# A change to a kernel

A Trainium2 kernel in raw Bass. Each change is traced through the code before it is run; then its result is given, and at the end why.

## The inputs

From the reference program:

~~~python
kernel_name = 'mk_gnn_ffn_d1_gnn_r8_297c6f'
~~~

The reference program's inputs, by name, type and shape:

~~~text
x: float32 [12500, 256]
src: int32 [200000]
dst: int32 [200000]
edge_weight: float32 [200000]
L0_gnn_weight: float32 [256, 256]
L0_gnn_b: float32 [256]
L0_ffn_gamma: float32 [256]
L0_ffn_beta: float32 [256]
L0_ffn_Wr: float32 [256, 8]
L0_ffn_br: float32 [8]
L0_ffn_W1: float32 [8, 256, 512]
L0_ffn_b1: float32 [8, 512]
L0_ffn_W2: float32 [8, 512, 256]
L0_ffn_b2: float32 [8, 256]
~~~

## The kernel

This version passes the check below. Parts that the changes do not touch are left out, as marked.

~~~python
from contextlib import ExitStack
import concourse.bass as bass
from concourse import mybir
F32 = mybir.dt.float32
I32 = mybir.dt.int32
U32 = mybir.dt.uint32
BF16 = mybir.dt.bfloat16
F16 = mybir.dt.float16
ALU = mybir.AluOpType
ACT = mybir.ActivationFunctionType
AX_X = mybir.AxisListType.X
P = 128
NODES, D = 12500, 256
EDGES = 200000
EXPERTS, HID = 8, 512
EPS = 1e-5
NT = -(-NODES // P)
TAIL = NODES - (NT - 1) * P
KD, KH = D // P, HID // P
# ... lines 20 to 24 left out
BINS = NT + 1
# ... lines 26 to 29 left out
SLOTT = STEPS * PER
NSLOT = SLOTT * P
FAR = 1 << 20
BEYOND = float(1 << 25)
EROWS = 2 * P
NE = (2 * NODES + EXPERTS * (EROWS - 1)) // EROWS
NE += NE % 2
FILLS = 16
ECAP = (-(-NODES // EROWS) + 1) * EROWS
ZERO_AT = EXPERTS * ECAP
LANES = 7
# ... lines 41 to 46 stand in the diff
    return i * len(steps) + steps.index(name) + 1
def rounds(eng, n, body):
    body(0)
    with eng.Fori(1, n - 1) as i:
        body(i)
    body(n - 1)
def is_first(i):
    return isinstance(i, int) and i == 0
def is_last(i, n):
    return isinstance(i, int) and i == n - 1
# ... lines 57 to 59 left out
POS = ("int", "row", "col", "addr", "rec")
RT_DVE = ("stats", "aggr", "rstd", "scaled", "xn")
# ... lines 62 to 77 stand in the diff
        def sem(name):
            return ctx.enter_context(nc.semaphore(name))
        def sem2(name):
            return [sem(f"{name}{i}") for i in range(2)]
        acc = sb("acc", [P, NT, D])
        flat = acc[:, :, :].rearrange("p t d -> p (t d)")
        wsize = EXPERTS * KD * HID // 2
        w1h, w1l = (flat[:, k * wsize:(k + 1) * wsize].bitcast(F16)
                    .rearrange("p (e k n) -> p e k n", e=EXPERTS, k=KD) for k in range(2))
        w2h, w2l = (flat[:, k * wsize:(k + 1) * wsize].bitcast(F16)
# ... lines 88 to 96 stand in the diff
        src_sb, dst_sb = (flat[:, k * COLS:(k + 1) * COLS].bitcast(I32) for k in range(2))
        ew_sb = flat[:, 2 * COLS:3 * COLS]
        ramp_i = flat[:, 3 * COLS:3 * COLS + SLOTT].bitcast(I32)
        late = recs_f.rearrange("p t w -> p (t w)")
        y_rt = late[:, 0:2 * LANES * D].rearrange("p (b s n) -> p b s n", b=2, s=LANES)
        xnT_rt = late[:, 2 * LANES * D:3 * LANES * D].rearrange("p (s n) -> p s n", s=LANES)
        stats_at = 3 * LANES * D
        mv_x1 = late[:, stats_at:stats_at + 2 * NT].rearrange("p (t w) -> p t w", w=2)
        std_x1, rstd_x1, shift_x1 = (late[:, stats_at + k * NT:stats_at + (k + 1) * NT] for k in range(2, 5))
        ended = late[0:1, stats_at:stats_at + NE * EXPERTS].rearrange("p (j e) -> p j e", e=EXPERTS)
        ex_xT = late[:, 0:4 * EROWS].bitcast(F16).rearrange("p (s n) -> p s n", s=2)
        ex_hh, ex_hl = (late[:, 4 * EROWS * (1 + k):4 * EROWS * (2 + k)].bitcast(F16)
                        .rearrange("p (s n) -> p s n", s=2) for k in range(2))
        fill = sb("fill", [P, SLOTT // FILLS, 4], I32)
# ... lines 111 to 117 stand in the diff
        onesf = sb("onesf", [P, P])
        ident = sb("ident", [P, P])
        ident16 = sb("ident16", [P, P], F16)
# ... lines 121 to 128 left out
        work = sb("work", [P, 4 * KD * HID])
        one_hots = BINS * PER // 2
        hot = work[:, 0:2 * one_hots].bitcast(BF16).rearrange("p (s b c) -> p s b c", s=2, b=BINS)
# ... lines 132 to 143 stand in the diff
        bintile_i = sb("bintile_i", [P, BINS], I32)
        bintile = sb("bintile", [P, BINS])
# ... lines 146 to 169 left out
        em8 = sb("em8", [P, EXPERTS])
        b1_rows = sb("b1_rows", [EXPERTS * KH, P])
        b1T = sb("b1T", [P, EXPERTS * KH])
        logits = sb("logits", [P, LANES, EXPERTS])
# ... lines 174 to 192 stand in the diff
        etile = sb("etile", [P, EXPERTS])
        eend = sb("eend", [P, EXPERTS])
# ... lines 195 to 202 stand in the diff
        def counts(b):
            return bank[b][:, 0:NG].rearrange("p (b c) -> p b c", c=GRP)
        def hot_of(sub, gidx):
            return hot[:, sub, :, GRP * gidx:GRP * gidx + GRP]
        s_src, s_edge, s_par = sem("s_src"), sem("s_edge"), sem("s_par")
# ... lines 208 to 213 stand in the diff
        s_mid, s_base, s_based, s_colT, s_ends, s_tbl = (sem(n) for n in (
            "s_mid", "s_base", "s_based", "s_colT", "s_ends", "s_tbl"))
        s_rank, s_read, s_count, s_red, s_pos = (sem(n) for n in (
            "s_rank", "s_read", "s_count", "s_red", "s_pos"))
        s_scat = sem2("s_scat")
        s_xin, s_ln_dve, s_ln_act, s_ln_pe, s_hst = (sem2(n) for n in (
            "s_xin", "s_ln_dve", "s_ln_act", "s_ln_pe", "s_hst"))
        s_recin = sem2("s_recin")
        s_row = [sem(f"s_row{k}") for k in range(PER)]
        s_pick, s_sum, s_acc = sem("s_pick"), sem("s_sum"), sem("s_acc")
        s_rt_dve, s_rt_act, s_rtT_pe, s_rtT_act, s_lg_pe, s_x1st = (sem(n) for n in (
# ... lines 225 to 240 stand in the diff
            eng.sem_inc(s_held[which], 1)
        def loads(eng, ap, top):
            return nc.values_load_multi_w_load_instructions(
                ap, engines=(eng.engine,), min_val=0, max_val=top, skip_runtime_bounds_check_because="a table of the program's own")[1]
# ... lines 245 to 250 left out
        def _(sp):
# ... lines 252 to 264 left out
            sp.wait_ge(s_zero, 2)
            part = SLOTT // FILLS
            grid = edges_sorted.rearrange("(p t) w -> p t w", p=P)
# ... lines 268 to 274 stand in the diff
                    n = TAIL if is_last(i, NP_) and sub else P
                    if not is_first(i):
                        sp.wait_ge(s_ln_dve[sub], done(LN_DVE, "norm", i - 1))
                    sp.dma_start(xin[0:n, sub, :], x_rows[bass.ds(t * P, n), :]).then_inc(s_xin[sub], 16)
                for sub in range(2):
                    t = 2 * i + sub
                    sp.wait_ge(s_ln_act[sub], done(LN_ACT, "h", i))
                    sp.dma_start(h_rows[bass.ds(t * P, P), :], h_out[:, sub, :]).then_inc(s_hst[sub], 16)
# ... lines 283 to 285 left out
            def sorted_step(i):
                for sub in range(2):
                    step = 2 * i + sub
                    if not is_first(i):
                        sp.wait_ge(s_sum, PER * (step - 1))
# ... lines 291 to 312 stand in the diff
                             .rearrange("p a h d -> p (a h) d")).then_inc(s_exin[sub], 16)
            for sub in range(2):
                load_rows(0, sub)
            def expert_step(i):
# ... lines 317 to 346 stand in the diff
            g.iota(ramp_i, [[1, SLOTT]], base=0, channel_multiplier=0).then_inc(s_const, 1)
            g.iota(numbers[:, :, :], [[1, BINS], [0, PER]], base=0, channel_multiplier=0,
                   allow_small_or_imprecise_dtypes=True).then_inc(s_numbers, 1)
# ... lines 350 to 354 left out
            g.affine_select(out=tri[:, :], in_=tri[:, :], compare_op=ALU.is_gt, fill=0.0, base=0,
                            pattern=[[1, P]], channel_multiplier=-1).then_inc(s_const, 1)
            g.affine_select(out=rest[:, :], in_=rest[:, :], compare_op=ALU.is_ge, fill=0.0, base=0,
                            pattern=[[-1, P]], channel_multiplier=1).then_inc(s_const, 1)
            g.affine_select(out=ident[:, :], in_=ident[:, :], compare_op=ALU.not_equal, fill=1.0, base=0,
# ... lines 360 to 366 stand in the diff
                    held(pool, "pool", s_pos, done(POS, "rec", 2 * i + sub))
                    for k in range(PER):
                        pool.indirect_dma_start(
                            out=edges_sorted[:, :],
                            out_offset=bass.IndirectOffsetOnAxis(ap=addr[:, sub, k:k + 1], axis=0),
                            in_=rec_out[:, sub, k, :], in_offset=None,
                            bounds_check=NSLOT - 1, oob_is_err=False).then_inc(s_scat[sub], 16)
            rounds(pool, NP_, scatter_step)
            pool.wait_ge(s_cleared, 2)
            for sub in range(2):
                pool.wait_ge(s_hst[sub], 16 * NP_)
            def gather_step(i):
                for sub in range(2):
                    step = 2 * i + sub
                    held(pool, "pool", s_recin[sub], 16 * (i + 1))
                    for k in range(PER):
                        if k % 4 == 0 and not (is_first(i) and sub == 0):
                            held(pool, "pool", s_sum, PER * step - PER + k + 4)
                        pool.indirect_dma_start(
                            out=rows[:, k, :], out_offset=None, in_=h_rows[:, :],
                            in_offset=bass.IndirectOffsetOnAxis(ap=rec_in[:, sub, k, 0:1], axis=0),
                            bounds_check=NODES - 1, oob_is_err=False).then_inc(s_row[k], 16)
            rounds(pool, STEPS // 2, gather_step)
            def dispatch_turns(i):
# ... lines 391 to 397 stand in the diff
                            pool.indirect_dma_start(
                                out=expert_in[:, :],
                                out_offset=bass.IndirectOffsetOnAxis(ap=slot_st[0:n, b, c, k:k + 1], axis=0),
# ... lines 401 to 419 stand in the diff
            pe.wait_ge(s_made, 7)
            pe.wait_ge(s_const, 9)
            def hist_step(i):
                for sub in range(2):
                    pe.wait_ge(s_hot, 2 * i + sub + 1)
                    for gidx in range(GRPS):
                        last = mm(counts(gidx % 2), ones[:, :], hot_of(sub, gidx),
                                  start=is_first(i) and sub == 0 and gidx < 2,
                                  stop=is_last(i, NP_) and sub == 1 and gidx >= GRPS - 2, skip_group_check=True)
                    last.then_inc(s_hist, 1)
            rounds(pe, NP_, hist_step)
            pe.wait_ge(s_ends, 1)
            mm(bank[2][0:NT, 0:1], binend[0:1, 0:NT], onesf[0:1, 0:1], start=True, stop=True).then_inc(s_colT, 1)
# ... lines 433 to 436 left out
            pe.wait_ge(s_past, 1)
# ... lines 438 to 442 left out
            def rank(t, sub, gidx):
                if gidx == 0:
                    pe.wait_ge(s_hot, t + (NT + 1))
# ... lines 446 to 451 left out
            def ln_T(i, sub):
                pe.wait_ge(s_ln_dve[sub], done(LN_DVE, "norm", i))
                for k in range(KD):
                    last = nc.tensor.transpose(bank[2 + sub][:, k * P:(k + 1) * P],
                                               normed[:, sub, k * P:(k + 1) * P], ident[:, :])
                last.then_inc(s_ln_pe[sub], 1)
            def ln_h(i, sub):
                pe.wait_ge(s_ln_act[sub], done(LN_ACT, "nT", i))
                for k in range(KD):
                    last = mm(bank[4 + sub][:, 0:D], normedT[:, sub, k * P:(k + 1) * P], gw_sb[:, k, :],
# ... lines 462 to 542 left out
            def expert_step(i):
                exp = loads(pe, tile_expert[0:1, bass.ds(2 * i, 2)], EXPERTS - 1)
                for sub in range(2):
                    xT = ex_xT[:, sub, :].rearrange("p (w k n) -> p w k n", w=2, k=KD)
                    pe.wait_ge(s_exT_act[sub], i + 1)
                    for c in range(KH):
                        for k in range(KD):
                            w = [t[:, bass.ds(exp[sub], 1), k, c * P:(c + 1) * P].rearrange("p a n -> p (a n)")
                                 for t in (w1h, w1l)]
                            last = pairs_mm(bank[4 * sub + 1 + c // 2][:, c % 2 * EROWS:(c % 2 + 1) * EROWS],
# ... lines 553 to 557 left out
                for sub in range(2):
                    pe.wait_ge(s_ex_dve[sub], done(EX_DVE, "low_b", i))
                    for h in range(2):
                        for c in range(KH):
# ... lines 562 to 564 left out
                            last = pairs_mm(bank[4 * sub + 3][:, h * D:(h + 1) * D],
# ... lines 566 to 570 left out
        def _(act):
# ... lines 572 to 615 left out
            def y_of(turn, b):
                for k in range(LANES):
                    at = LANES * turn + k
# ... lines 619 to 624 stand in the diff
                    turn = 2 * i + b
                    act.wait_ge(s_rt_dve, done(RT_DVE, "aggr", turn))
                    a.activation(std_rt[:, :], mv_rt[:, :, 1], ACT.Sqrt, bias=eps[:, 0:1]).then_inc(s_rt_act, 1)
                    if not (is_last(i, TURNS // 2) and b):
# ... lines 629 to 634 stand in the diff
                    a.copy(pairs[:, b, :, 0:D], y_rt[:, b]).then_inc(s_rt_act, 1)
                    for k in range(0, LANES, 2):
                        n = min(2, LANES - k)
                        act.wait_ge(s_rtT_pe, lane_banks * turn + k // 2 + 1)
                        a.copy(xnT_rt[:, k:k + n, :],
# ... lines 640 to 655 stand in the diff
            def take_xT(i):
                for sub in range(2):
                    act.wait_ge(s_exT_pe[sub], i + 1)
                    a.copy(ex_xT[:, sub, :], bank[4 * sub][:, :].bitcast(F16)).then_inc(s_exT_act[sub], 1)
            take_xT(0)
            def expert_step(i):
                exp = loads(act, tile_expert[0:1, bass.ds(2 * i, 2)], EXPERTS - 1)
                for sub in range(2):
                    for half in range(2):
                        held(act, "act", s_ex_pe[sub], done(EX_PE, ("up_a", "up_b")[half], i))
                        for c in range(2 * half, 2 * half + 2):
                            last = a.activation(ex_h[:, sub, c * EROWS:(c + 1) * EROWS],
# ... lines 668 to 670 left out
                        last.then_inc(s_ex_act[sub], 1)
# ... lines 672 to 675 left out
        def _(dve):
            v = nc.vector
            link_count = [0]
            def link(ins, s=s_mid):
                link_count[0] += 1
                ins.then_inc(s, 1)
                dve.wait_ge(s, link_count[0])
            v.memset(src_sb[:, :], NT * P).then_inc(s_made, 1)
# ... lines 684 to 688 left out
            v.memset(xin[:, :, :], 0.0).then_inc(s_made, 1)
            v.memset(chosen[:, :, :], 0.0)
# ... lines 691 to 696 stand in the diff
            link(v.tensor_scalar(ramp_i[:, 0:COLS], src_sb[:, :], 7, None, ALU.arith_shift_right))
# ... lines 698 to 705 left out
            link(v.tensor_scalar(em8[:, :], ramp[:, 0:EXPERTS], float(EXPERTS), None, ALU.subtract))
            dve.wait_ge(s_const, 9)
            link(v.tensor_copy(ident16[:, :], ident[:, :]))
            v.sem_inc(s_cleared, 1)
            dve.wait_ge(s_par, 16 * 6)
            dve.wait_ge(s_numbers, 1)
            def one_hot(t, sub):
                cols = bins16[:, bass.ds(PER * t, PER)].unsqueeze(1).broadcast_to([P, BINS, PER])
                v.tensor_tensor(hot[:, sub, :, :], numbers[:, :, :], cols, ALU.is_equal).then_inc(s_hot, 1)
            def hist_step(i):
                for sub in range(2):
                    if not is_first(i):
# ... lines 718 to 720 left out
            dve.wait_ge(s_hist, NT)
# ... lines 722 to 738 left out
            v.tensor_scalar(past[0:NT, :], ramp[0:NT, :], endcol[0:NT, 0:1], None, ALU.is_ge).then_inc(s_past, 1)
            quarter = SLOTT // 4
            for q in range(4):
                dve.wait_ge(s_tbl, 4)
                v.tensor_scalar(tile_bin[0:1, q * quarter:(q + 1) * quarter], bank[3 + q][0:1, 0:quarter],
                                float(NT - 1), None, ALU.min).then_inc(s_tbl, 1)
# ... lines 745 to 823 left out
            def stats_turn(i):
                for k in range(LANES):
                    last = v.bn_stats(stats_rt[:, k, :], acc[:, bass.ds(LANES * i + k, 1), :]
                                      .rearrange("p a d -> p (a d)"))
                last.then_inc(s_stats, 1)
                held(dve, "dve", s_stats, 3 * i + 1)
                for k in range(LANES):
                    last = v.bn_aggr(mv_rt[:, k, :], stats_rt[:, k, :])
                last.then_inc(s_stats, 1)
                dve.wait_ge(s_stats, 3 * i + 2)
                v.tensor_copy(mv_x1[:, bass.ds(LANES * i, LANES), :], mv_rt[:, :, :]).then_inc(s_stats, 1)
            rounds(dve, TURNS, stats_turn)
            dve.wait_ge(s_stats, 3 * TURNS)
# ... lines 837 to 840 left out
            v.scalar_tensor_tensor(out=shift_x1[:, :], in0=mv_x1[:, :, 0], scalar=-1.0, in1=rstd_x1[:, :],
                                   op0=ALU.mult, op1=ALU.mult).then_inc(s_scale, 1)
            def over_experts(ap):
                return ap.unsqueeze(2).broadcast_to([P, LANES, EXPERTS])
            def over_lanes(ap):
                return ap.unsqueeze(1).broadcast_to([P, LANES, EXPERTS])
            def low_parts(turn, b):
                dve.wait_ge(s_rt_act, done(RT_ACT, "high", turn))
                v.tensor_tensor(pairs[:, b, :, D:HL], y_rt[:, b], pairs[:, b, :, 0:D], ALU.subtract).then_inc(s_low, 1)
            def top_two(turn, last_turn):
                def top(name, ins):
                    ins.then_inc(s_top, 1)
                    dve.wait_ge(s_top, done(TOP, name, turn))
                def largest(c, values):
                    n = c + 1
# ... lines 856 to 863 stand in the diff
                    logits[:, :, :], bank[4][:, 0:LANES * EXPERTS].rearrange("p (t e) -> p t e", e=EXPERTS),
                    over_lanes(br_sb[:, :]), ALU.add))
# ... lines 866 to 869 left out
                if last_turn:
                    v.tensor_scalar(hots[:, :, LANES - 1, :], hots[:, :, LANES - 1, :], valid[:, 0:1], None,
# ... lines 872 to 880 stand in the diff
                    dve.wait_ge(s_place, done(PLACE, name, turn))
                dve.wait_ge(s_prefix, turn + 1)
                counted = bank[5][:, 0:(LANES + 1) * EXPERTS].rearrange("p (t e) -> p t e", e=EXPERTS)
                place("slot", v.tensor_tensor(slot[:, :, :], counted[:, 0:LANES, :], over_lanes(taken[:, :]), ALU.add))
                v.tensor_tensor(taken[:, :], taken[:, :], counted[:, LANES, :], ALU.add).then_inc(s_place, 1)
                place("own", v.tensor_tensor(own[:, :, :, :], hots[:, :, :, :],
                                             slot[:, :, :].unsqueeze(1).broadcast_to([P, 2, LANES, EXPERTS]), ALU.mult))
                place("sum", v.tensor_reduce(own_slot[:, :, :], own[:, :, :, :], AX_X, ALU.add))
# ... lines 889 to 895 stand in the diff
                    v.scalar_tensor_tensor(out=low[:, e].rearrange("p k n -> p (k n)"), in0=w_in[:, e % 2, n, :],
                                           scalar=WSCALE, in1=high[:, e].rearrange("p k n -> p (k n)"),
                                           op0=ALU.mult, op1=ALU.subtract).then_inc(s_wlow, 1)
            def router_turns(i):
                for b in range(2):
                    turn = 2 * i + b
                    first_turn = is_first(i) and b == 0
                    def lanes(one):
                        for k in range(LANES):
                            last = one(k)
                        last.then_inc(s_rt_dve, 1)
                    def stats_of(k):
                        dve.wait_ge(s_y, LANES * turn + k + 1)
# ... lines 909 to 915 left out
                    dve.wait_ge(s_rt_act, done(RT_ACT, "std", turn))
                    v.reciprocal(rstd_rt[:, :], std_rt[:, :]).then_inc(s_rt_dve, 1)
                    dve.wait_ge(s_rt_dve, done(RT_DVE, "rstd", turn))
# ... lines 919 to 921 left out
                    dve.wait_ge(s_rt_dve, done(RT_DVE, "scaled", turn))
# ... lines 923 to 940 left out
            router_turns(TURNS // 2 - 1)
            low_parts(TURNS - 1, 1)
            for e in range(2, 4):
# ... lines 944 to 950 stand in the diff
            link(v.tensor_scalar(count[:, :], count[:, :], float(EROWS - 1), None, ALU.add))
# ... lines 952 to 962 left out
            link(v.tensor_reduce(tile_sum[:, :], ended, AX_X, ALU.add))
            link(v.tensor_tensor(tile_sum[:, :], tile_sum[:, :], steps, ALU.add))
            link(v.tensor_scalar(tile_block[:, :], tile_sum[:, :], float(ZERO_AT // EROWS), None, ALU.min))
# ... lines 966 to 989 stand in the diff
                        dve.wait_ge(s_ex_act[sub], done(EX_ACT, ("gelu_a", "gelu_b")[half], i))
                        v.tensor_copy(ex_hh[:, sub, part], ex_h[:, sub, part]).then_inc(s_ex_dve[sub], 1)
                        dve.wait_ge(s_ex_dve[sub], done(EX_DVE, ("high_a", "high_b")[half], i))
                        v.tensor_tensor(ex_hl[:, sub, part], ex_h[:, sub, part], ex_hh[:, sub, part],
# ... lines 994 to 1032 stand in the diff
    import numpy as _np
    import concourse.bacc as _bacc
# ... lines 1035 to 1046 left out
~~~

## The check

Each version is built for the chip and then run in the instruction-level simulator with its race detector on. The run must end, and the outputs must be finite and agree with the reference within bounds. A version can fail by a data race, a semaphore race, a deadlock, NaN or inf, wrong values, a read of memory that it has not written, or a refusal by the build. The simulator fills memory that was never written with NaN and refuses most reads of bytes that still belong to an earlier tile.

## Change 1, to the kernel above

~~~diff
--- before.py
+++ after.py
@@ -41,6 +41,8 @@
 TURNS = NT // LANES
 assert TURNS * LANES == NT and TURNS % 2 == 0
 HL = 2 * D
+NOTE = 4
+ROW = HL + 2 * NOTE
 WSCALE = 64.0
 HUGE = 3.0e38
 def done(steps, name, i):
@@ -62,16 +64,15 @@
 RT_ACT = ("std", "high")
 TOP = ("logits", "max1", "equal1", "number1", "first1", "hot1", "masked",
        "max2", "equal2", "number2", "first2", "hot2", "chosen")
-PLACE = ("slot", "taken", "own", "sum", "int", "keep")
+PLACE = ("slot", "taken", "own", "sum", "int")
+GATES = ("node", "next", "first", "total", "gate1", "gate2")
 EX_PE = ("up_a", "up_b", "down")
 EX_ACT = ("gelu_a", "gelu_b")
-EX_DVE = ("high_a", "low_a", "high_b", "low_b", "y")
+EX_DVE = ("high_a", "low_a", "high_b", "low_b", "y", "gated")
 def gnn_moe(nc, x, src, dst, edge_weight, gw, gb, gamma, beta, wr, br, w1, b1, w2, b2, out):
     h_rows = nc.dram_tensor("h_rows", (NT * P, D), F32).ap()
     edges_sorted = nc.dram_tensor("edges_sorted", (NSLOT, 4), I32).ap()
-    x1_rows = nc.dram_tensor("x1_rows", (NT * P, D), F32).ap()
-    expert_in = nc.dram_tensor("expert_in", (ZERO_AT + EROWS, HL), F16).ap()
-    expert_out = nc.dram_tensor("expert_out", (NE * EROWS, D), F32).ap()
+    expert_in = nc.dram_tensor("expert_in", (ZERO_AT + EROWS, ROW), F16).ap()
     with ExitStack() as ctx:
         def sb(name, shape, dt=F32):
             return ctx.enter_context(nc.sbuf_tensor(name, shape, dt))
@@ -88,9 +89,6 @@
                     .rearrange("p (e k n) -> p e k n", e=EXPERTS, k=KH) for k in range(2, 4))
         b2_sb = flat[:, 4 * wsize:4 * wsize + EXPERTS * D].rearrange("p (e n) -> p e n", e=EXPERTS)
         assert 4 * wsize + EXPERTS * D <= NT * D
-        csize = 2 * LANES * D
-        got1, got2, x1_in, summed = (flat[:, k * csize:(k + 1) * csize]
-                                     .rearrange("p (b s n) -> p b s n", b=2, s=LANES) for k in range(4))
         recs = sb("recs", [P, COLS, 4], I32)
         recs_f = recs[:, :, :].bitcast(F32)
         bins16 = sb("bins16", [P, COLS], BF16)
@@ -111,7 +109,7 @@
         fill_f = fill[:, :, :].bitcast(F32)
         ramp = sb("ramp", [P, SLOTT])
         past = sb("past", [P, SLOTT], BF16)
-        zeros = sb("zeros", [P, EROWS // P * HL], F16)
+        empty = sb("empty", [P, EROWS // P, ROW], F16)
         tri = sb("tri", [P, P], BF16)
         rest = sb("rest", [P, P], BF16)
         ones = sb("ones", [P, P], BF16)
@@ -132,12 +130,14 @@
         numbers = work[:, 2 * one_hots:3 * one_hots].bitcast(BF16).rearrange("p (b c) -> p b c", b=BINS)
         prod = work[:, 3 * one_hots:3 * one_hots + 2 * BINS * GRP].rearrange("p (s b c) -> p s b c", s=2, b=BINS)
         w_in = work[:, :].rearrange("p (b w n) -> p b w n", b=2, w=2)
+        ex_row = work[:, 0:2 * ROW].rearrange("p (s h n) -> p s h n", s=2, h=2)
+        ex_x = work[:, 0:2 * ROW].bitcast(F16).rearrange("p (s h n) -> p s h n", s=2, h=2)
         rows = sb("rows", [P, PER, D])
         rows_flat = rows[:, :, :].rearrange("p k d -> p (k d)")
-        pairs = rows_flat[:, 0:2 * LANES * D].bitcast(F16).rearrange("p (b s n) -> p b s n", b=2, s=LANES)
+        pairs = rows_flat[:, 0:LANES * ROW].bitcast(F16).rearrange("p (b s n) -> p b s n", b=2, s=LANES)
+        notes = rows_flat[:, 0:LANES * ROW].rearrange("p (b s n) -> p b s n", b=2, s=LANES)[:, :, :, D:D + NOTE]
         ex_h = rows_flat[:, 0:8 * EROWS].rearrange("p (s n) -> p s n", s=2)
         ex_y = rows_flat[:, 8 * EROWS:12 * EROWS].rearrange("p (s h n) -> p s h n", s=2, h=2)
-        ex_x = rows_flat[:, 12 * EROWS:16 * EROWS].bitcast(F16).rearrange("p (s h n) -> p s h n", s=2, h=2)
         totals, base = (rows_flat[:, k * CHAINS * BINS:(k + 1) * CHAINS * BINS]
                         .rearrange("p (c b) -> p c b", c=CHAINS) for k in range(2))
         binsum = sb("binsum", [P, BINS])
@@ -174,19 +174,21 @@
         masked = sb("masked", [P, LANES, EXPERTS])
         hots = sb("hots", [P, 2, LANES, EXPERTS])
         vals = sb("vals", [P, 2, LANES])
-        first = sb("first", [P, LANES])
+        first = sb("first", [P, 2, LANES])
+        node = sb("node", [P, LANES], I32)
         chosen = sb("chosen", [P, LANES + 1, EXPERTS], BF16)
         slot = sb("slot", [P, LANES, EXPERTS])
         own = sb("own", [P, 2, LANES, EXPERTS])
         own_slot = sb("own_slot", [P, 2, LANES])
         taken = sb("taken", [P, EXPERTS])
         taken_i = sb("taken_i", [1, EXPERTS], I32)
-        slots_f = sb("slots_f", [P, 2, NT])
-        part = sb("part", [P, 2, NT])
-        near = sb("near", [P, 2, NT])
-        slots = sb("slots", [P, 2, NT], I32)
         slot_st = sb("slot_st", [P, 2, 2, LANES], I32)
-        gate = sb("gate", [P, NT, 2])
+        note = sb("note", [P, 2, 2, NOTE])
+        is_top = sb("is_top", [P, 2, 2])
+        gate_top = sb("gate_top", [P, 2, 2])
+        gate_second = sb("gate_second", [P, 2, 2])
+        gate = sb("gate", [P, 2, 2])
+        node_st = sb("node_st", [P, 2, 2], I32)
         gap = sb("gap", [P, EXPERTS])
         count = sb("count", [P, EXPERTS])
         etile_i = sb("etile_i", [P, EXPERTS], I32)
@@ -195,8 +197,9 @@
         tile_sum = sb("tile_sum", [1, NE])
         tile_expert = sb("tile_expert", [1, NE], I32)
         tile_block = sb("tile_block", [1, NE], I32)
-        dn = sb("dn", [P, NT])
-        den = sb("den", [P, NT])
+        less = sb("less", [P, LANES])
+        ratio = sb("ratio", [P, LANES])
+        total = sb("total", [P, LANES])
         bank = [ctx.enter_context(nc.psum_tensor(f"bank{i}", [P, 512], F32)) for i in range(8)]
         NG = GRP * BINS
         assert NG <= 512
@@ -208,6 +211,8 @@
         s_const, s_made, s_recs = sem("s_const"), sem("s_made"), sem("s_recs")
         s_fill, s_zero, s_zeroed = sem("s_fill"), sem("s_zero"), sem("s_zeroed")
         s_stats, s_scale, s_stdx = sem("s_stats"), sem("s_scale"), sem("s_stdx")
+        s_gates, s_note, s_pass = sem("s_gates"), sem2("s_note"), sem("s_pass")
+        s_less, s_ratio = sem("s_less"), sem("s_ratio")
         s_top, s_place, s_prefix, s_valid, s_tail = (sem(n) for n in (
             "s_top", "s_place", "s_prefix", "s_valid", "s_tail"))
         s_hot, s_hist = sem("s_hot"), sem("s_hist")
@@ -225,16 +230,14 @@
             "s_rt_dve", "s_rt_act", "s_rtT_pe", "s_rtT_act", "s_lg_pe", "s_x1st"))
         s_y, s_low = sem("s_y"), sem("s_low")
         s_b1, s_b1T, s_b1c, s_b2 = sem("s_b1"), sem("s_b1T"), sem("s_b1c"), sem("s_b2")
-        s_exp, s_past, s_etab = sem("s_exp"), sem("s_past"), sem("s_etab")
+        s_past, s_etab = sem("s_past"), sem("s_etab")
         s_disp = sem2("s_disp")
         s_win, s_whigh, s_wlow = sem2("s_win"), sem("s_whigh"), sem("s_wlow")
         s_exin, s_ex_pe, s_ex_act, s_ex_dve, s_exst = (
             sem2("s_exin"), sem2("s_ex_pe"), sem2("s_ex_act"), sem2("s_ex_dve"), sem2("s_exst"))
         s_exT_pe, s_exT_act = sem2("s_exT_pe"), sem2("s_exT_act")
-        s_cx, s_cidx, s_cg, s_cdve, s_out = (sem2(n) for n in (
-            "s_cx", "s_cidx", "s_cg", "s_cdve", "s_out"))
         s_numbers = sem("s_numbers")
-        s_gate, s_cleared = sem("s_gate"), sem("s_cleared")
+        s_cleared = sem("s_cleared")
         s_held = {n: sem(f"s_held_{n}") for n in ("pool", "act", "dve")}
         def held(eng, which, s, value):
             eng.wait_ge(s, value)
@@ -268,7 +271,7 @@
             for k in range(FILLS):
                 sp.dma_start(grid[:, k * part:(k + 1) * part, :], fill[:, :, :]).then_inc(s_fill, 16)
             sp.dma_start(expert_in[ZERO_AT:ZERO_AT + EROWS, :].rearrange("(p t) d -> p (t d)", p=P),
-                         zeros[:, :]).then_inc(s_zeroed, 16)
+                         empty[:, :, :].rearrange("p t d -> p (t d)")).then_inc(s_zeroed, 16)
             def node_tile(i):
                 for sub in range(2):
                     t = 2 * i + sub
@@ -291,22 +294,23 @@
                     sp.dma_start(rec_in[:, sub, :, :],
                                  grid[:, bass.ds(step * PER, PER), :]).then_inc(s_recin[sub], 16)
             rounds(sp, STEPS // 2, sorted_step)
-            x1_grid = x1_rows.rearrange("(t p) d -> p t d", p=P)
+            out_grid = out[0:(NT - 1) * P, :].rearrange("(t p) d -> p t d", p=P)
             sp.wait_ge(s_acc, SLOTT)
             for k in range(LANES):
-                sp.dma_start(x1_grid[:, k * TURNS:(k + 1) * TURNS, :],
-                             acc[:, k * TURNS:(k + 1) * TURNS, :]).then_inc(s_x1st, 16)
+                n = min(TURNS, NT - 1 - k * TURNS)
+                sp.dma_start(out_grid[:, k * TURNS:k * TURNS + n, :],
+                             acc[:, k * TURNS:k * TURNS + n, :]).then_inc(s_x1st, 16)
+            sp.dma_start(out[(NT - 1) * P:NODES, :], acc[0:TAIL, NT - 1, :]).then_inc(s_x1st, 16)
             sp.wait_ge(s_tail, 1)
             tails = loads(sp, taken_i[0:1, :], ZERO_AT - EROWS)
             for e in range(EXPERTS):
                 sp.dma_start(expert_in[bass.ds(tails[e], EROWS), :].rearrange("(p t) d -> p (t d)", p=P),
-                             zeros[:, :]).then_inc(s_zeroed, 16)
+                             empty[:, :, :].rearrange("p t d -> p (t d)")).then_inc(s_zeroed, 16)
             for b in range(2):
                 sp.wait_ge(s_disp[b], 32 * LANES * (TURNS // 2))
             sp.wait_ge(s_zeroed, 16 * (EXPERTS + 1))
             sp.wait_ge(s_etab, 1)
             in_grid = expert_in.rearrange("(t h p) d -> p t h d", p=P, h=2)
-            out_grid = expert_out.rearrange("(t p) d -> p t d", p=P)
             def load_rows(i, sub):
                 block_at = loads(sp, tile_block[0:1, bass.ds(2 * i + sub, 1)], ZERO_AT // EROWS)[0]
                 sp.dma_start(ex_x[:, sub], in_grid[:, bass.ds(block_at, 1), :, :]
@@ -317,30 +321,9 @@
                 if not is_last(i, NE // 2):
                     for sub in range(2):
                         sp.wait_ge(s_exT_pe[sub], i + 1)
+                        sp.wait_ge(s_note[sub], i + 1)
                         load_rows(i + 1, sub)
-                for sub in range(2):
-                    sp.wait_ge(s_ex_dve[sub], done(EX_DVE, "y", i))
-                    sp.dma_start(out_grid[:, bass.ds(2 * (2 * i + sub), 2), :], ex_y[:, sub])\
-                        .then_inc(s_exst[sub], 16)
             rounds(sp, NE // 2, expert_step)
-            for sub in range(2):
-                sp.wait_ge(s_exst[sub], 16 * (NE // 2))
-            out_full = out[0:(NT - 1) * P, :].rearrange("(t p) d -> p t d", p=P)
-            def combine_turns(i):
-                for b in range(2):
-                    if not is_first(i):
-                        sp.wait_ge(s_cdve[b], 2 * LANES * i)
-                    sp.dma_start(x1_in[:, b], x1_grid[:, bass.ds(LANES * (2 * i + b), LANES), :])\
-                        .then_inc(s_cx[b], 16)
-                for b in range(2):
-                    n = LANES - 1 if is_last(i, TURNS // 2) and b else LANES
-                    sp.wait_ge(s_cdve[b], 2 * LANES * (i + 1))
-                    sp.dma_start(out_full[:, bass.ds(LANES * (2 * i + b), n), :], summed[:, b, 0:n, :])\
-                        .then_inc(s_out[b], 16)
-            rounds(sp, TURNS // 2, combine_turns)
-            sp.dma_start(out[(NT - 1) * P:NODES, :], summed[0:TAIL, 1, LANES - 1, :]).then_inc(s_out[1], 16)
-            sp.wait_ge(s_out[0], 16 * (TURNS // 2))
-            sp.wait_ge(s_out[1], 16 * (TURNS // 2) + 16)
         @block.gpsimd
         def _(pool):
             g = nc.gpsimd
@@ -360,7 +343,7 @@
                             pattern=[[-1, P]], channel_multiplier=1).then_inc(s_const, 1)
             g.affine_select(out=valid[:, :], in_=valid[:, :], compare_op=ALU.is_ge, fill=0.0, base=TAIL - 1,
                             pattern=[[0, 1]], channel_multiplier=-1).then_inc(s_const, 1)
-            g.memset(zeros[:, :], 0.0).then_inc(s_zero, 1)
+            g.iota(node[:, :], [[P, LANES]], base=0, channel_multiplier=1).then_inc(s_numbers, 1)
             pool.wait_ge(s_fill, 16 * FILLS)
             def scatter_step(i):
                 for sub in range(2):
@@ -391,7 +374,7 @@
                 for b in range(2):
                     turn = 2 * i + b
                     held(pool, "pool", s_low, turn + 1)
-                    held(pool, "pool", s_place, done(PLACE, "int", turn))
+                    held(pool, "pool", s_gates, done(GATES, "gate2", turn))
                     for k in range(LANES):
                         n = TAIL if is_last(i, TURNS // 2) and b and k == LANES - 1 else P
                         for c in range(2):
@@ -401,19 +384,22 @@
                                 in_=pairs[0:n, b, k, :], in_offset=None,
                                 bounds_check=ZERO_AT - 1, oob_is_err=False).then_inc(s_disp[b], 16)
             rounds(pool, TURNS // 2, dispatch_turns)
+            pool.wait_ge(s_x1st, 16 * (LANES + 1))
+            def add_step(i):
+                for sub in range(2):
+                    held(pool, "pool", s_ex_dve[sub], done(EX_DVE, "gated", i))
+                    if sub:
+                        held(pool, "pool", s_exst[0], 32 * (i + 1))
+                    elif not is_first(i):
+                        held(pool, "pool", s_exst[1], 32 * i)
+                    for h in range(2):
+                        pool.indirect_dma_start(
+                            out=out[:, :], out_offset=bass.IndirectOffsetOnAxis(ap=node_st[:, sub, h:h + 1], axis=0),
+                            in_=ex_y[:, sub, h, :], in_offset=None, compute_op=ALU.add,
+                            bounds_check=NODES - 1, oob_is_err=False).then_inc(s_exst[sub], 16)
+            rounds(pool, NE // 2, add_step)
             for sub in range(2):
-                pool.wait_ge(s_exst[sub], 16 * (NE // 2))
-            def fetch_turns(i):
-                for b in range(2):
-                    held(pool, "pool", s_cidx[b], i + 1)
-                    for k in range(LANES):
-                        n = TAIL if is_last(i, TURNS // 2) and b and k == LANES - 1 else P
-                        for c, got in enumerate((got1, got2)):
-                            pool.indirect_dma_start(
-                                out=got[0:n, b, k, :], out_offset=None, in_=expert_out[:, :],
-                                in_offset=bass.IndirectOffsetOnAxis(ap=slot_st[0:n, b, c, k:k + 1], axis=0),
-                                bounds_check=NE * EROWS - 1, oob_is_err=False).then_inc(s_cg[b], 16)
-            rounds(pool, TURNS // 2, fetch_turns)
+                pool.wait_ge(s_exst[sub], 32 * (NE // 2))
         @block.tensor
         def _(pe):
             mm = nc.tensor.matmul
@@ -619,6 +605,9 @@
                     a.activation(y_rt[:, b, k, :], acc[:, bass.ds(at, 1), :].rearrange("p a d -> p (a d)"),
                                  ACT.Identity, bias=shift_x1[:, bass.ds(at, 1)],
                                  scale=rstd_x1[:, bass.ds(at, 1)]).then_inc(s_y, 1)
+            def ratio_of(turn):
+                act.wait_ge(s_less, turn + 1)
+                a.activation(ratio[:, :], less[:, :], ACT.Exp).then_inc(s_ratio, 1)
             y_of(0, 0)
             def router_turns(i):
                 for b in range(2):
@@ -629,6 +618,8 @@
                         if not (is_first(i) and b == 0):
                             held(act, "act", s_low, turn)
                         y_of(turn + 1, 1 - b)
+                    if not (is_first(i) and b == 0):
+                        ratio_of(turn - 1)
                     if not is_first(i):
                         held(act, "act", s_disp[b], 32 * LANES * i)
                     act.wait_ge(s_rt_dve, done(RT_DVE, "xn", turn))
@@ -640,16 +631,15 @@
                                bank[k // 2][:, 0:n * D].rearrange("p (s n) -> p s n", s=n)).then_inc(s_rtT_act, 1)
                     if is_last(i, TURNS // 2):
                         if b == 0:
-                            act.wait_ge(s_x1st, 16 * LANES)
+                            act.wait_ge(s_x1st, 16 * (LANES + 1))
                             act.wait_ge(s_y, LANES * 2 * i)
                             act.dma_start(b2_sb, b2.partition_broadcast(P)).then_inc(s_b2, 16)
                         for e in range(2 * b, 2 * b + 2):
                             next_weights(e)
             rounds(act, TURNS // 2, router_turns)
+            ratio_of(TURNS - 1)
             for e in range(4, EXPERTS):
                 next_weights(e)
-            act.wait_ge(s_exp, 1)
-            a.activation(den[:, :], dn[:, :], ACT.Exp).then_inc(s_exp, 1)
             act.wait_ge(s_etab, 1)
             act.wait_ge(s_wlow, 2 * EXPERTS)
             act.wait_ge(s_b1c, 1)
@@ -691,6 +681,8 @@
             link(v.memset(fill[:, :, :], 0))
             v.memset(fill_f[:, :, 1], 2.0 * P)
             v.memset(fill[:, :, 0], FAR).then_inc(s_zero, 1)
+            link(v.memset(empty[:, :, :], 0.0))
+            v.memset(empty[:, :, :].bitcast(I32)[:, :, D:D + 1], FAR).then_inc(s_zero, 1)
             dve.wait_ge(s_const, 1)
             link(v.tensor_copy(ramp[:, :], ramp_i))
             dve.wait_ge(s_src, 32)
@@ -856,8 +848,8 @@
                     top(f"max{n}", v.tensor_reduce(vals[:, c, :], values, AX_X, ALU.max))
                     top(f"equal{n}", v.tensor_tensor(hots[:, c], values, over_experts(vals[:, c, :]), ALU.is_equal))
                     top(f"number{n}", v.tensor_tensor(hots[:, c], hots[:, c], over_lanes(em8[:, :]), ALU.mult))
-                    top(f"first{n}", v.tensor_reduce(first[:, :], hots[:, c], AX_X, ALU.min))
-                    top(f"hot{n}", v.tensor_tensor(hots[:, c], over_lanes(em8[:, :]), over_experts(first[:, :]),
+                    top(f"first{n}", v.tensor_reduce(first[:, c, :], hots[:, c], AX_X, ALU.min))
+                    top(f"hot{n}", v.tensor_tensor(hots[:, c], over_lanes(em8[:, :]), over_experts(first[:, c, :]),
                                                    ALU.is_equal))
                 dve.wait_ge(s_lg_pe, turn + 1)
                 top("logits", v.tensor_tensor(
@@ -872,9 +864,7 @@
                                     ALU.mult).then_inc(s_valid, 1)
                     dve.wait_ge(s_valid, 1)
                 v.tensor_tensor(chosen[:, 0:LANES, :], hots[:, 0], hots[:, 1], ALU.add).then_inc(s_top, 1)
-                less = v.tensor_tensor(dn[:, bass.ds(LANES * turn, LANES)], vals[:, 1, :], vals[:, 0, :], ALU.subtract)
-                if last_turn:
-                    less.then_inc(s_exp, 1)
+                v.tensor_tensor(less[:, :], vals[:, 1, :], vals[:, 0, :], ALU.subtract).then_inc(s_less, 1)
             def places(turn, b, earlier):
                 def place(name, ins):
                     ins.then_inc(s_place, 1)
@@ -889,7 +879,16 @@
                 if earlier is not None:
                     held(dve, "dve", s_disp[b], 32 * LANES * earlier)
                 v.tensor_copy(slot_st[:, b], own_slot[:, :, :]).then_inc(s_place, 1)
-                v.tensor_copy(slots_f[:, :, bass.ds(LANES * turn, LANES)], own_slot[:, :, :]).then_inc(s_place, 1)
+                note_i = notes[:, b].bitcast(I32)
+                v.tensor_copy(note_i[:, :, 0], node[:, :]).then_inc(s_gates, 1)
+                v.tensor_scalar(node[:, :], node[:, :], float(LANES * P), None, ALU.add).then_inc(s_gates, 1)
+                v.tensor_copy(notes[:, b, :, 1], first[:, 0, :]).then_inc(s_gates, 1)
+                dve.wait_ge(s_ratio, turn + 1)
+                v.tensor_scalar(total[:, :], ratio[:, :], 1.0, None, ALU.add).then_inc(s_gates, 1)
+                dve.wait_ge(s_gates, done(GATES, "total", turn))
+                v.reciprocal(notes[:, b, :, 2], total[:, :]).then_inc(s_gates, 1)
+                dve.wait_ge(s_gates, done(GATES, "gate1", turn))
+                v.tensor_tensor(notes[:, b, :, 3], notes[:, b, :, 2], ratio[:, :], ALU.mult).then_inc(s_gates, 1)
             def low_weights(e):
                 for n, (high, low) in enumerate(((w1h, w1l), (w2h, w2l))):
                     dve.wait_ge(s_whigh, 2 * e + n + 1)
@@ -944,7 +943,7 @@
                 low_weights(e)
             top_two(TURNS - 1, True)
             places(TURNS - 1, 1, TURNS // 2 - 1)
-            dve.wait_ge(s_place, done(PLACE, "keep", TURNS - 1))
+            dve.wait_ge(s_place, done(PLACE, "int", TURNS - 1))
             v.tensor_copy(taken_i[:, :], taken[0:1, :]).then_inc(s_tail, 1)
             link(v.tensor_scalar(gap[:, :], em8[:, :], float(EXPERTS), float(ECAP), ALU.add, ALU.mult))
             link(v.tensor_tensor(count[:, :], taken[:, :], gap[:, :], ALU.subtract))
@@ -966,24 +965,23 @@
             v.sem_inc(s_etab, 1)
             for e in range(4, EXPERTS):
                 low_weights(e)
-            link(v.tensor_scalar(gap[:, :], gap[:, :], -float(EROWS), None, ALU.mult))
-            link(v.tensor_copy(near[:, :, :], slots_f[:, :, :]))
-            for e in range(1, EXPERTS):
-                link(v.tensor_scalar(part[:, :, :], slots_f[:, :, :], float(e * ECAP), gap[:, e - 1:e],
-                                     ALU.is_ge, ALU.mult))
-                link(v.tensor_tensor(near[:, :, :], near[:, :, :], part[:, :, :], ALU.add))
-            link(v.tensor_copy(slots[:, :, :], near[:, :, :]))
-            dve.wait_ge(s_exp, 2)
-            link(v.tensor_scalar(dn[:, :], den[:, :], 1.0, None, ALU.add))
-            link(v.reciprocal(gate[:, :, 0], dn[:, :]))
-            v.tensor_tensor(gate[:, :, 1], gate[:, :, 0], den[:, :], ALU.mult).then_inc(s_gate, 1)
-            def stage_slots(turn, b):
-                return v.tensor_copy(slot_st[:, b], slots[:, :, bass.ds(LANES * turn, LANES)])
             dve.wait_ge(s_wlow, 2 * EXPERTS)
             dve.wait_ge(s_b2, 16)
             dve.wait_ge(s_etab, 1)
             def expert_step(i):
                 exp = loads(dve, tile_expert[0:1, bass.ds(2 * i, 2)], EXPERTS - 1)
+                for sub in range(2):
+                    dve.wait_ge(s_exin[sub], 16 * (i + 1))
+                    v.tensor_copy(note[:, sub], ex_row[:, sub, :, D:D + NOTE]).then_inc(s_note[sub], 1)
+                    dve.wait_ge(s_note[sub], i + 1)
+                    v.tensor_scalar(is_top[:, sub, :], note[:, sub, :, 1], em8[:, bass.ds(exp[sub], 1)], None,
+                                    ALU.is_equal).then_inc(s_pass, 1)
+                dve.wait_ge(s_pass, 4 * i + 2)
+                v.tensor_tensor(gate_top[:, :, :], is_top[:, :, :], note[:, :, :, 2], ALU.mult).then_inc(s_pass, 1)
+                v.scalar_tensor_tensor(out=gate_second[:, :, :], in0=is_top[:, :, :], scalar=1.0, in1=note[:, :, :, 3],
+                                       op0=ALU.subtract, op1=ALU.mult).then_inc(s_pass, 1)
+                dve.wait_ge(s_pass, 4 * i + 4)
+                v.tensor_tensor(gate[:, :, :], gate_top[:, :, :], gate_second[:, :, :], ALU.subtract)
                 for sub in range(2):
                     for half in range(2):
                         part = slice(half * 2 * EROWS, (half + 1) * 2 * EROWS)
@@ -994,39 +992,19 @@
                                         ALU.subtract).then_inc(s_ex_dve[sub], 1)
                 for sub in range(2):
                     if not is_first(i):
-                        dve.wait_ge(s_exst[sub], 16 * i)
+                        held(dve, "dve", s_exst[sub], 32 * i)
                     dve.wait_ge(s_ex_pe[sub], done(EX_PE, "down", i))
                     v.scalar_tensor_tensor(
                         out=ex_y[:, sub], in0=bank[4 * sub + 3][:, :].rearrange("p (h n) -> p h n", h=2),
                         scalar=1.0 / WSCALE, in1=b2_sb[:, bass.ds(exp[sub], 1), :].broadcast_to([P, 2, D]),
                         op0=ALU.mult, op1=ALU.add).then_inc(s_ex_dve[sub], 1)
+                    v.tensor_copy(node_st[:, sub, :], note[:, sub, :, 0].bitcast(I32))
+                    dve.wait_ge(s_ex_dve[sub], done(EX_DVE, "y", i))
+                    for h in range(2):
+                        last = v.tensor_scalar(ex_y[:, sub, h, :], ex_y[:, sub, h, :], gate[:, sub, h:h + 1], None,
+                                               ALU.mult)
+                    last.then_inc(s_ex_dve[sub], 1)
             rounds(dve, NE // 2, expert_step)
-            dve.wait_ge(s_gate, 1)
-            for b in range(2):
-                dve.wait_ge(s_disp[b], 32 * LANES * (TURNS // 2))
-                stage_slots(b, b).then_inc(s_cidx[b], 1)
-            def combine_turns(i):
-                for b in range(2):
-                    turn = 2 * i + b
-                    n = LANES * i
-                    dve.wait_ge(s_cx[b], 16 * (i + 1))
-                    dve.wait_ge(s_cg[b], 32 * LANES * (i + 1))
-                    if not is_first(i):
-                        dve.wait_ge(s_out[b], 16 * i)
-                    for k in range(LANES):
-                        v.scalar_tensor_tensor(out=x1_in[:, b, k, :], in0=got1[:, b, k, :],
-                                               scalar=gate[:, bass.ds(LANES * turn + k, 1), 0],
-                                               in1=x1_in[:, b, k, :], op0=ALU.mult, op1=ALU.add)\
-                            .then_inc(s_cdve[b], 1)
-                    dve.wait_ge(s_cdve[b], 2 * n + LANES)
-                    for k in range(LANES):
-                        v.scalar_tensor_tensor(out=summed[:, b, k, :], in0=got2[:, b, k, :],
-                                               scalar=gate[:, bass.ds(LANES * turn + k, 1), 1],
-                                               in1=x1_in[:, b, k, :], op0=ALU.mult, op1=ALU.add)\
-                            .then_inc(s_cdve[b], 1)
-                    if not is_last(i, TURNS // 2):
-                        stage_slots(turn + 2, b).then_inc(s_cidx[b], 1)
-            rounds(dve, TURNS // 2, combine_turns)
 _INS = ['x', 'src', 'dst', 'edge_weight', 'L0_gnn_weight', 'L0_gnn_b', 'L0_ffn_gamma', 'L0_ffn_beta',
         'L0_ffn_Wr', 'L0_ffn_br', 'L0_ffn_W1', 'L0_ffn_b1', 'L0_ffn_W2', 'L0_ffn_b2']
 def kernel(**inputs):
~~~

### Trace

1. Inventory, in diff order.
- Constants: NOTE = 4, ROW = 512 + 8 = 520 f16 = 260 words. PLACE loses "keep", GATES gets six names, EX_DVE gets "gated".
- DRAM: `x1_rows` and `expert_out` go; `expert_in` widens to ROW.
- SBUF: the combine buffers in `acc` go; `zeros` becomes `empty`; `ex_row` and `ex_x` are now views of `work`; `pairs` widens and `notes` is a view of it. `first`, `node`, the note and gate tiles, `less`, `ratio` and `total` are new or reshaped.
- Semaphores: `s_gates`, `s_note`, `s_pass`, `s_less` and `s_ratio` arrive; `s_exp`, `s_gate` and the `s_c*` group go.
- SP: x1 goes to `out`; `load_rows(i + 1)` also waits for `s_note`; the store and combine loops go.
- Pool: the memset gives way to an iota of `node`; dispatch is gated by `s_gates`; `add_step` accumulates into `out`.
- ACT: `ratio_of`. DVE: `empty`, `less`, notes, gates, gated y.

2. Shapes. `ex_x` is `work[:, 0:2 * ROW]`, 1040 words or 2080 f16, which (2, 2, n) makes n = 520, the same as an `expert_in` row. `ex_row` has n = 260, and `D:D + NOTE` is 256:260, the last four words. `pairs` takes 7 * 520 = 3640 words, or 7280 f16 = 2 * 7 * 520. The capacity of `rows` rests on PER, which is left out. `notes` are f16 512..519, beyond `HL`, so the high and low copies miss them.

3. `empty` as I32 is [P, 2, 260], with word 256 set to FAR. It is ordered after the zero memset by `link`. `s_zero` now gets both increments from DVE, the `fill` one first, then `empty`. SP's `sp.wait_ge(s_zero, 2)` therefore covers both tiles. Every padding row carries node 1<<20, beyond `bounds_check=NODES - 1`, and is skipped.

4. Does the `node` iota disturb `dve.wait_ge(s_numbers, 1)`? Both increments come from Pool, `numbers` issued first, and the queue is FIFO, so the value 1 belongs to `numbers`. The first DVE read of `node` comes after the whole scatter and gather phases, whose Pool instructions follow the iota. Turn 0 writes nodes 0..127 + 128k, then adds 896, which is LANES * P. Turn 1 starts at 896. These are correct.

5. Gates. Per turn `s_gates` rises by six: node, next, first, total, gate1, gate2. The `total` read waits for `done(GATES, "total", turn)`, and gate2 waits for gate1. Turn 0 awaits 4, then 5; Pool awaits 6. ACT runs `ratio_of(turn - 1)` one turn late, with a final `ratio_of(TURNS - 1)` after the rounds. `places` for turn t waits for `s_ratio` at t + 1. The last needs ACT to leave `router_turns`, whose waits on earlier weights are partly left out; `low_weights` 2 and 3 precede `top_two(TURNS - 1, True)` on DVE, so no cycle appears in the printed lines.

6. `s_x1st` now counts seven grid DMAs plus the tail, 16 * 8. Both ACT and Pool wait for `16 * (LANES + 1)`, so the overwriting of `acc` by weights and the adds into `out` both follow the full landing. The k = 6 slice has TURNS - 1 tiles and the tail DMA holds the last one.

7. Adds. For i = 0: sub 0 waits "gated", sub 1 also waits `s_exst[0]` at 32. At i = 1, sub 0 waits `s_exst[1]` at 32. Between the two h DMAs of one block nothing waits. Their rows belong to one expert, where a node has one slot, so the bytes differ. Repeated FAR rows write nothing. DVE holds `s_exst[sub]` at 32 * i before rewriting `ex_y` and `node_st`. That closes the reuse.

8. Expert notes. `s_pass` per trip: two is_top, gate_top, gate_second, so the waits 4i + 2 and 4i + 4 match. The is_top value compares e - 8 with `first`, also e - 8. For the second choice (0 - 1) * gate2, subtracted from 0, gives +gate2; for the top it gives gate1 - 0. The arithmetic is right.

9. The moved view of `ex_x` remains. Before, it lived in `rows_flat[:, 12 * EROWS:16 * EROWS]`. Now sub 0 covers `work` words 0..519 and sub 1 covers 520..1039. `w_in` is the whole `work`, 4096 words as (b, w, n) = (2, 2, 1024). So `w_in[:, 0, 0]` is words 0..1023 and `w_in[:, 0, 1]` starts at 1024. The expert rows overlay the weight staging of every even e. Question: is staging finished when SP issues `load_rows(0, sub)`?

10. SP's waits before that DMA are all printed: `s_tail`, `s_disp[b]` at 32 * LANES * (TURNS // 2), `s_zeroed`, and `sp.wait_ge(s_etab, 1)`. On DVE the code reads `v.sem_inc(s_etab, 1)` and then `for e in range(4, EXPERTS): low_weights(e)`. `low_weights(4)` and `low_weights(6)` take `in0=w_in[:, e % 2, n, :]` with e % 2 = 0, words 0..2047. They come after the increment that frees SP. `s_disp` follows DVE's gate2 of the last turn, still earlier than `low_weights(4)`. `s_zeroed` comes from SP's own DMAs and `s_tail` from before the table. No wait on `s_wlow` exists on SP; the waits `s_wlow, 2 * EXPERTS` stand on PE, ACT and DVE only.

11. By hand: `s_etab` = 1 with `s_wlow` at 8 (e = 0..3 done). SP sends rows into words 0..1039 while DVE reads expert 4's staged w1 from words 0..1023 for `s_wlow` 9. Expert 6's weights must then be staged in the same words, since buffer 0 holds them after expert 4. The staging DMA's own lines are left out, but the DVE reads are printed and suffice. The write by SP and the DVE reads have no path between them in either direction: the `low_weights` path waits only for `s_whigh`, never `s_exin`. As the engines are independent, this is an unordered write against a read.

12. Later trips: `load_rows(i + 1)` waits `s_exT_pe` and `s_note`, so both readers of `ex_x` are covered. Only the first pair of loads is open.

13. Weighing. Steps 2 to 8 leave nothing firm. Steps 9 to 11 give an overlap that no semaphore orders on any schedule: the row loads into `work` against `w_in` for experts 4 and 6. Corrupted weights or notes could follow as values, but the race detector should object at that access first. The forecast is a data race.

Verdict before the run: it fails with a data race (chance of passing: 4 in 100).

### Result

The version failed with a data race.

~~~text
RaceCondition: Single-core race (core 0)
READ(node) without proper synchronization with prior op WRITE(node) which is Pool instruction #16, but this READ is only synchronized with Pool instructions through #15.
Prior Instruction I-341 :  PL Iota out=[dt.int32@node_set:[[7, 128], [1, 7]]] pattern=[[128, 7]] base=0 channel_multiplier=1  update:S[s_numbers]++1
Current Instruction I-6568 : DVE TensorCopy out=[dt.int32@rows_set+256:[[4096, 128], [260, 7]]] in=[dt.int32@node_set:[[7, 128], [1, 7]]]  update:S[s_gates]++1
~~~

## Why change 1 failed

Another version passed the same check. Against the failing version (the hunks that bear on the fault; 10 others are left out):

~~~diff
--- before.py
+++ after.py
@@ -105,11 +105,15 @@
         ex_xT = late[:, 0:4 * EROWS].bitcast(F16).rearrange("p (s n) -> p s n", s=2)
         ex_hh, ex_hl = (late[:, 4 * EROWS * (1 + k):4 * EROWS * (2 + k)].bitcast(F16)
                         .rearrange("p (s n) -> p s n", s=2) for k in range(2))
+        ex_row = late[:, 12 * EROWS:12 * EROWS + 4 * ROW].rearrange("p (s h n) -> p s h n", s=2, h=2)
+        ex_words, ex_x = (late[:, 12 * EROWS:12 * EROWS + 4 * ROW].bitcast(dt)
+                          .rearrange("p (s h n) -> p s h n", s=2, h=2) for dt in (I32, F16))
+        assert 12 * EROWS + 4 * ROW <= stats_at
         fill = sb("fill", [P, SLOTT // FILLS, 4], I32)
         fill_f = fill[:, :, :].bitcast(F32)
         ramp = sb("ramp", [P, SLOTT])
         past = sb("past", [P, SLOTT], BF16)
-        empty = sb("empty", [P, EROWS // P, ROW], F16)
+        empty = sb("empty", [P, EROWS // P, ROW], I32)
         tri = sb("tri", [P, P], BF16)
         rest = sb("rest", [P, P], BF16)
         ones = sb("ones", [P, P], BF16)
@@ -130,12 +134,11 @@
         numbers = work[:, 2 * one_hots:3 * one_hots].bitcast(BF16).rearrange("p (b c) -> p b c", b=BINS)
         prod = work[:, 3 * one_hots:3 * one_hots + 2 * BINS * GRP].rearrange("p (s b c) -> p s b c", s=2, b=BINS)
         w_in = work[:, :].rearrange("p (b w n) -> p b w n", b=2, w=2)
-        ex_row = work[:, 0:2 * ROW].rearrange("p (s h n) -> p s h n", s=2, h=2)
-        ex_x = work[:, 0:2 * ROW].bitcast(F16).rearrange("p (s h n) -> p s h n", s=2, h=2)
         rows = sb("rows", [P, PER, D])
         rows_flat = rows[:, :, :].rearrange("p k d -> p (k d)")
-        pairs = rows_flat[:, 0:LANES * ROW].bitcast(F16).rearrange("p (b s n) -> p b s n", b=2, s=LANES)
-        notes = rows_flat[:, 0:LANES * ROW].rearrange("p (b s n) -> p b s n", b=2, s=LANES)[:, :, :, D:D + NOTE]
+        pairs = rows_flat[:, 0:2 * LANES * ROW].bitcast(F16).rearrange("p (b s n) -> p b s n", b=2, s=LANES)
+        notes = rows_flat[:, 0:2 * LANES * ROW].rearrange("p (b s n) -> p b s n", b=2, s=LANES)[:, :, :, D:ROW]
+        row_words = rows_flat[:, 0:2 * LANES * ROW].bitcast(I32).rearrange("p (b s n) -> p b s n", b=2, s=LANES)
         ex_h = rows_flat[:, 0:8 * EROWS].rearrange("p (s n) -> p s n", s=2)
         ex_y = rows_flat[:, 8 * EROWS:12 * EROWS].rearrange("p (s h n) -> p s h n", s=2, h=2)
         totals, base = (rows_flat[:, k * CHAINS * BINS:(k + 1) * CHAINS * BINS]
@@ -700,7 +704,7 @@
             link(v.tensor_copy(ident16[:, :], ident[:, :]))
             v.sem_inc(s_cleared, 1)
             dve.wait_ge(s_par, 16 * 6)
-            dve.wait_ge(s_numbers, 1)
+            dve.wait_ge(s_numbers, 2)
             def one_hot(t, sub):
                 cols = bins16[:, bass.ds(PER * t, PER)].unsqueeze(1).broadcast_to([P, BINS, PER])
                 v.tensor_tensor(hot[:, sub, :, :], numbers[:, :, :], cols, ALU.is_equal).then_inc(s_hot, 1)
~~~

The message names the pair: Pool `Iota` I-341 writes `node`, and DVE `TensorCopy` I-6568, which is `v.tensor_copy(note_i[:, :, 0], node[:, :])`, reads it.

The change gave `s_numbers` two increments, first `numbers`, then `node`, but left DVE on `dve.wait_ge(s_numbers, 1)`. The first increment satisfies it. `dve.wait_ge(s_const, 9)` likely covers the Pool instructions up to `valid`, just before the new iota, which fits "only synchronized with Pool instructions through #15". The node iota is #16. Nothing printed later waits for its completion. The scatter and gather that Pool issues afterwards signal DMA completions and waits passed, not the iota's. In the original kernel only `numbers` incremented the semaphore, so 1 sufficed.

The repair's `dve.wait_ge(s_numbers, 2)` is a real cure: it awaits the iota's own increment.

The rule comes from the message; the skill's GPSIMD page agrees that completion gates only what waits on the instruction's semaphore. On a chip, whole scatter and gather phases lie between write and read, so stale data is very unlikely, though no page guarantees it (not run).

The trace in hindsight. The forecast was right, but by a wrong cause: steps 9 to 11 decided it on `work`. The real pair passed under step 4, which closed on "whose Pool instructions follow the iota". That is position in a queue; DVE was synchronized only through #15. Step 13's "Steps 2 to 8 leave nothing firm" is false: `dve.wait_ge(s_numbers, 1)` leaves `node` unawaited. Its "the race detector should object at that access first" is false too: the detector stopped at I-6568. Step 2's doubt on `rows` is settled: the message gives a partition step of 4096 words against 3640. Steps 5, 9, 10 and 11 touch left-out staging or weight lines, and step 10's "are all printed" is too strong: SP lines 252 to 264 and 283 to 285 are left out, and only the waits from `sp.wait_ge(s_sum, PER * (step - 1))` on are printed in full. The overlap with `w_in` was never reached by this run; the passing version moves `ex_row` and `ex_x` to `late`, so it lacks that overlap.

To carry over. When a change adds an increment to an existing semaphore, raise the wait of every engine that reads the newly written tile and that nothing else orders after the write. The DMA completions and waits passed that Pool signals afterwards do not stand for the completion of an earlier Pool write that Pool has neither waited for nor drained.
